# A change to a kernel

A Trainium2 kernel in raw Bass. Each change is traced through the code before it is run; then its result is given, and at the end why.

## The inputs

The reference program's inputs, by name, type and shape:

~~~text
x: float32 [12500, 64]
src: int32 [200000]
dst: int32 [200000]
edge_attr_64: float32 [200000, 64]
edge_attr_64_n2: float32 [200000, 64]
edge_attr_64_n3: float32 [200000, 64]
L0_gnn_Wg1: float32 [64, 64]
L0_gnn_Wl1: float32 [64, 64]
L0_gnn_Ws1: float32 [64, 64]
L0_gnn_b1: float32 [64]
L0_gnn_Wg2: float32 [64, 64]
L0_gnn_Wl2: float32 [64, 64]
L0_gnn_Ws2: float32 [64, 64]
L0_gnn_b2: float32 [64]
L0_gnn_Wgo: float32 [64, 64]
L0_gnn_Wlo: float32 [64, 64]
L0_gnn_Wso: float32 [64, 64]
L0_gnn_bo: float32 [64]
L1_gnn_W1: float32 [64, 192]
L1_gnn_b1: float32 [64]
L1_gnn_W2: float32 [64, 192]
L1_gnn_b2: float32 [64]
~~~

## The kernel

This version passes the check below. Parts that the changes do not touch are left out, as marked.

~~~python
from contextlib import ExitStack
import numpy as np
import concourse.bass as bass
from concourse import mybir
ALU = mybir.AluOpType
ACT = mybir.ActivationFunctionType
AX = mybir.AxisListType
F32 = mybir.dt.float32
BF16 = mybir.dt.bfloat16
FP8 = mybir.dt.float8e4
I32 = mybir.dt.int32
P = 128
D = 64
N = 12500
E = 200000
T = -(-N // P)
N_FULL = N // P
N_LAST = N - N_FULL * P
EPS = 1e-5
K = 4
CHUNKS_MAX = (E + (K - 1) * T * T) // K
NB = 32 * -(-((CHUNKS_MAX + T * (P - 1)) // P) // 32)
MV = 8
NG = NB // MV
NQ = NB // 4
TURN = 16
NI = NB // TURN
ZERO = NB * P
SL = K * P
BIG = 1.0e6
COLS = E // P
REST = E - COLS * P
LANES = 5
STEPS = -(-(COLS + 1) // LANES)
KEYG = -(-(COLS + 1) // P)
KEYC = KEYG * P
PB = 11
PBATCHES = COLS // PB
EF, ET, STF, ONE, LS, LD, ROW = 0, D, 2 * D, 3 * D, 3 * D + 1, 3 * D + 2, 3 * D + 4
FEAT = ONE + 1
HW = 3 * D
GW = K * HW
KW = HW + 1
G1W = K * KW + K
A0 = HW // 2
DEG = A0 + D
F0 = DEG + 1
NW = F0 + FEAT
CLEAR = 16
NT = 7
NGROUPS = T // NT
assert STEPS % 6 == 1 and PBATCHES % 3 == 1 and COLS % PB == 0 and NB % (2 * TURN) == 0 and T % NT == 0
assert NB % CLEAR == 0 and STEPS * LANES <= KEYC
def build(nc, x, src, dst, ef, stf, et, Wg1, Wl1, Ws1, b1, Wg2, Wl2, Ws2, b2, Wgo, Wlo, Wso, bo,
          W1t, c1, W2t, c2, out):
    with ExitStack() as ctx:
        early = ExitStack()
        middle = ExitStack()
        def sb(name, shape, dt=F32):
            return ctx.enter_context(nc.sbuf_tensor(name, shape, dt))
        def sb_early(name, shape, dt=F32):
            return early.enter_context(nc.sbuf_tensor(name, shape, dt))
        def sb_middle(name, shape, dt=F32):
            return middle.enter_context(nc.sbuf_tensor(name, shape, dt))
        def sem(name):
            return ctx.enter_context(nc.semaphore(name))
        table = nc.dram_tensor("by_src", ((NB + 1) * SL, ROW), F32).ap()
        table_chunks = table.rearrange("(c k) w -> c (k w)", k=K)
        gb = nc.dram_tensor("gathered", (P * (NB + 1), GW), BF16).ap()
        gb_v = gb.rearrange("(p b) w -> p (b w)", p=P)
        gb1 = nc.dram_tensor("gathered1", (P * (NB + 1), G1W), BF16).ap()
        gb1_v = gb1.rearrange("(p b) w -> p (b w)", p=P)
        oht_d = {k: nc.dram_tensor(f"oht{k}", (P, NB * SL // 2), BF16).ap() for k in (1, 2)}
        tidrow = nc.dram_tensor("tidrow", (KEYC // LANES + 1, LANES * P), BF16).ap()
        ps = ctx.enter_context(nc.psum_tensor("ps", [P, 8, 512], F32))
# ... lines 76 to 145 left out
        def node_at(at, first, width):
            return node_flat[:, first:T * NW][:, bass.ds(at, width)]
        def parts_at(at):
            return node_flat[:, bass.ds(at, HW // 2)].bitcast(BF16)
# ... lines 150 to 158 left out
        ring1 = sb("ring1", [P, TURN, G1W], BF16)
# ... lines 160 to 172 left out
        def in_tiles(flat, at, w):
            return flat[:, at:at + NT * w].rearrange("p (t k) -> p t k", k=w)
# ... lines 175 to 218 left out
        def chain(dve, ins):
            vcount[0] += 1
            ins.then_inc(s_v, 1)
            dve.wait_ge(s_v, vcount[0])
        class Wide:
            def __init__(self, name, k):
# ... lines 225 to 227 left out
                self.oh = sem(f"{name}_oh")
                self.tr = sem(f"{name}_tr")
                self.oht = sem(f"{name}_oht")
                self.mm = sem(f"{name}_mm")
# ... lines 232 to 252 left out
            def __init__(self, number, k):
                self.k, self.i0, self.q0, self.n0 = k, number * NI, number * NQ, number * NB
                self.o0 = self.i0 + NI
                self.load, self.hc, self.mm, self.out = spread_load, spread_hc, spread_mm, spread_out
                self.g, self.gv = spread_g, spread_gv
# ... lines 258 to 269 left out
            def __init__(self, number, k):
                self.k, self.q0, self.n0 = k, number * NQ, number * NB
                self.f0, self.g0 = number * NQ, 16 * NI + (number + 1) * NI * 64
                self.idx, self.got, self.oh = sum_idx, sum_got[::4], sum_oh
                self.mm, self.red, self.add = sum_mm, sum_red, sum_add
        class Nodes:
            def __init__(self, name, number):
                self.number = number
                self.cat = sem(f"{name}_cat")
                self.tr = sem(f"{name}_tr")
                self.ct = sem(f"{name}_ct")
                self.mm = sem(f"{name}_mm")
                if number < 4:
                    self.neg = sem(f"{name}_neg")
                    self.exp = sem(f"{name}_exp")
                    self.whole = sem(f"{name}_whole")
# ... lines 286 to 290 left out
                if number > 2:
                    self.var = sem(f"{name}_var")
                    self.std = sem(f"{name}_std")
                self.front = sem(f"{name}_front")
                self.v = sem(f"{name}_v")
                self.done = sem(f"{name}_done")
# ... lines 297 to 303 left out
        TAIL_PB = PBATCHES // 3
        block = ctx.enter_context(nc.Block())
        def loop(eng, body):
            body(0, True)
            with eng.Fori(1, NI) as i:
                body(i, False)
        def tiles(k, start, count, engine):
            _, values = nc.values_load_multi_w_load_instructions(
                tile[k][0:1, bass.ds(start, count)], engines=[engine], min_val=0, max_val=(T - 1) * NW,
                skip_runtime_bounds_check_because="a tile's number is below T by construction")
            return values
        ps_t = [ps[:, 2 * u:2 * u + 2, :].rearrange("p a (t k) -> p (a t) k", k=P) for u in range(2)]
        ps_o = [ps[:, 4 + 2 * u:6 + 2 * u, :].rearrange("p a (t k) -> p (a t) k", k=P) for u in range(2)]
        def eight(ap):
            return ap.bitcast(FP8)
        def high(ap):
            return ap.bitcast(BF16)
        @block.sync
        def _(sp):
# ... lines 323 to 352 left out
            def places(s, use):
                sp.dma_start(ppos[:, s, :], pos[:, bass.ds((3 * use + s) * PB, PB)]).then_inc(s_plod[s], 16)
            AHEAD = -(-3 * PB // LANES)
# ... lines 356 to 383 left out
            def blocks(ap, first, count, w):
                return ap[:, bass.ds(first * w, count * w)]
            def together(ap):
                return ap.rearrange("p b w -> p (b w)")
            def wide_by_dst(q):
                def body(i, first):
                    for g in range(4):
                        j, h = 4 * i + g, g % 2
                        sp.wait_ge(q.oht, 4 * j + 4)
                        sp.nop(nofuse=True)
                        sp.dma_start(blocks(oht_d[2], 4 * j, 4, SL // 2), together(oht[:, 4 * h:4 * h + 4, :])).then_inc(
                            q.out[h], 16)
                        sp.wait_ge(q.g, 4 * j + 4)
                        sp.wait_ge(q.gv, 4 * j + 4)
                        sp.nop(nofuse=True)
                        sp.dma_start(blocks(gb1_v, 4 * j, 4, G1W), together(got[:, 4 * h:4 * h + 4, :])).then_inc(
                            q.gout[h], 16)
                loop(sp, body)
# ... lines 402 to 411 left out
                def fetch(j, g):
                    sp.dma_start(together(oht_g[:, 4 * g:4 * g + 4, :]), blocks(oht_d[q.k], 4 * j, 4, SL // 2)).then_inc(
                        q.load[g], 16)
# ... lines 415 to 438 left out
                def fetch(f, u):
                    sp.dma_start(frows[:, u, :, :].rearrange("p k w -> p (k w)"), clears[:, f, :]).then_inc(feat_row[u], 16)
# ... lines 441 to 513 left out
            def offsets(g, c):
                return bass.IndirectOffsetOnAxis(ap=gidx[:, g, c:c + 1], axis=0)
            def wide_by_dst(q):
                pool.wait_ge(s_hpad, 1)
                def body(i, first):
                    for c in range(TURN):
                        b, g = TURN * i + c, c // 4
                        if c % 4 == 0:
                            pool.wait_ge(q.idx, 4 * i + (g + 1))
                        if not first or c > 7:
                            pool.wait_ge(q.mm, b - 7)
                            pool.wait_ge(q.loc, b - 7)
                            pool.wait_ge(q.gv, b - 7)
                        pool.nop(nofuse=True)
                        pool.indirect_dma_start(
                            out=rows[:, c % 8, :, :].rearrange("p k w -> p (k w)"), out_offset=None,
                            in_=table_chunks, in_offset=offsets(g, c % 4)).then_inc(q.row[c], 16)
                loop(pool, body)
# ... lines 532 to 570 left out
        def _(pe):
# ... lines 572 to 578 left out
            def histogram(j, u, first=False):
                pe.wait_ge(s_hoh, j + 1)
                for l in range(LANES):
                    mm = pe.matmul(ps[0:T, 0, 0:T], ohi[:, u, :, l], ohj[:, u, :, l], start=first and l == 0,
                                   stop=False, skip_group_check=True)
                mm.then_inc(s_hmm, 1)
# ... lines 585 to 603 left out
            HB = NB // 2
# ... lines 605 to 646 left out
            def turned(q, b, u, bank, one_hots):
                to = ps[:, bank, :].bitcast(BF16)
                for k in range(K):
                    mm = pe.transpose(to[:, k * P:(k + 1) * P], one_hots[:, :, k], ident_bf[:, :])
                mm.then_inc(q.tr, 1)
            def pick(bank, one_hots, parts):
                for k in range(K):
                    mm = pe.matmul(ps[:, bank + k // 2, k % 2 * HW:(k % 2 + 1) * HW],
                                   eight(one_hots)[:, k * P:(k + 1) * P], parts, start=True, stop=True,
                                   skip_group_check=True)
                return mm
            def feature_sum(bank, one_hots, rows_of):
                for k in range(K):
                    mm = pe.matmul(ps[:, bank, 0:FEAT], one_hots[:, k, :], rows_of[:, k, 0:FEAT], start=k == 0,
                                   stop=k == K - 1)
                return mm
            def wide_by_dst(q):
                def body(i, first):
                    for c in range(TURN):
                        b, u = TURN * i + c, c % 2
                        pe.wait_ge(q.oh, b + 1)
                        if not first or c > 1:
                            pe.wait_ge(q.oht, b - 1)
                        turned(q, b, u, 2 + u, oh[:, c % 4])
                        pe.wait_ge(q.ohf, b + 1)
                        if not first or c > 1:
                            pe.wait_ge(q.add, b - 1)
                        feature_sum(u, ohf[:, u], rows[:, c % 8]).then_inc(q.mm, 1)
                        pe.wait_ge(q.oht, b + 1)
                        pe.wait_ge(q.hc, b + 1)
                        if not first or c > 1:
                            pe.wait_ge(q.g, b - 1)
                            pe.wait_ge(q.gv, b - 1)
                        pe.nop(nofuse=True)
                        pick(4 + 2 * u, oht[:, c % 8, :], hring[:, c % 8, :]).then_inc(q.gmm, 1)
                loop(pe, body)
            def wide_by_src(q):
                def body(i, first):
                    for g in range(4):
                        m, u = 4 * i + g, g % 2
                        pe.wait_ge(q.oh, m + 1)
                        if not first or g > 1:
                            pe.wait_ge(q.oht, m - 1)
                        to = ps[:, 2 * u:2 * u + 2, :].rearrange("p b c -> p (b c)").bitcast(BF16)
                        for e in range(4):
                            for k in range(K):
                                at = (e * K + k) * P
                                mm = pe.transpose(to[:, at:at + P], oh_w[u][:, e, :, k], ident_bf[:, :])
                        mm.then_inc(q.tr, 1)
                        pe.wait_ge(q.got[g], 64 * i + (16 * NI + 64))
                        if not first or g > 1:
                            pe.wait_ge(q.red, m - 1)
                        for e in range(4):
                            for k in range(K):
                                mm = pe.matmul(ps[:, 4 + 2 * u + e // 2, e % 2 * 256:e % 2 * 256 + KW], oh_w[u][:, e, :, k],
                                               ring1[:, 4 * g + e, k * KW:(k + 1) * KW], start=k == 0, stop=k == K - 1,
                                               skip_group_check=True)
                        mm.then_inc(q.mm, 1)
                loop(pe, body)
            def spread(q):
                if q.q0 > 0:
                    pe.wait_ge(feat_add, q.q0)
                def body(i, first):
                    for c in range(TURN):
                        n = TURN * i + (q.n0 + c)
                        if c % 4 == 0:
                            pe.wait_ge(q.load[c // 4], 16 * i + (16 * q.i0 + 16))
                        pe.wait_ge(q.hc, n + 1)
                        if not first or c > 3:
                            pe.wait_ge(q.g, n - 3)
                            pe.wait_ge(q.gv, n - 3)
                        pe.nop(nofuse=True)
                        pick(2 * (c % 4), oht_g[:, c, :], hring[:, c % 8, :]).then_inc(q.mm, 1)
                loop(pe, body)
            def sums(q):
                def body(i, first):
                    for g in range(4):
                        m, f, u = 4 * i + (q.q0 + g), 4 * i + (q.f0 + g), g % 2
                        pe.wait_ge(q.oh, m + 1)
                        pe.wait_ge(q.got[g], 64 * i + (q.g0 + 64))
                        if not first or g > 1:
                            pe.wait_ge(q.red, m - 1)
                        for e in range(4):
                            c = 4 * g + e
                            for k in range(K):
                                mm = pe.matmul(ps[:, 2 * u + e // 2, e % 2 * 256:e % 2 * 256 + HW], ohq[:, c % 8, :, k],
                                               ring[:, c, k * HW:(k + 1) * HW], start=k == 0, stop=k == K - 1,
                                               skip_group_check=True)
                        mm.then_inc(q.mm, 1)
                        pe.wait_ge(feat_ohf, f + 1)
                        pe.wait_ge(feat_row[u], 32 * i + (8 * q.f0 + (g // 2 * 16 + 16)))
                        if q.f0 > 0 or not first or g > 1:
                            pe.wait_ge(feat_add, f - 1)
                        feature_sum(4 + u, fohf[u], frows[:, u]).then_inc(feat_mm, 1)
                loop(pe, body)
            def layer(q):
                w = wts[q.number - 1]
                def turn(i, u):
                    pe.wait_ge(q.cat, i + 1)
                    for t in range(NT):
                        mm = pe.transpose(ps_t[u][:, t, :], cats[u][:, t, :], ident[:, :])
                    mm.then_inc(q.tr, 1)
                def product(i, u):
                    pe.wait_ge(q.ct, i + 1)
                    for t in range(NT):
                        mm = pe.matmul(ps_o[u][:, t, :], catTs[u][:, t, :], w[:, :], start=True, stop=True)
                    mm.then_inc(q.mm, 1)
                turn(0, 0)
                with pe.Fori(0, NGROUPS // 2 - 1) as half:
                    for u in range(2):
                        turn(2 * half + (u + 1), 1 - u)
                        product(2 * half + u, u)
                turn(NGROUPS - 1, 1)
                product(NGROUPS - 2, 0)
                product(NGROUPS - 1, 1)
            def last(q):
                def first_products(i, u):
                    pe.wait_ge(q.cat, i + 1)
                    for t in range(NT):
                        mm = pe.transpose(ps_t[0][:, t, :], cats[u][:, t, :], ident[:, :])
                    mm.then_inc(q.tr, 1)
                    pe.wait_ge(q.cat2, i + 1)
                    for t in range(NT):
                        mm = pe.transpose(ps_t[1][:, t, :], cats2[u][:, t, :], ident[:, :])
                    mm.then_inc(q.tr, 1)
                    pe.wait_ge(q.ct, i * 3 + 2)
                    for t in range(NT):
                        pe.matmul(ps_o[u][:, t, :], catTs[1][:, t, :], w_n2[:, :], start=True, stop=False,
                                  skip_group_check=True)
                        mm = pe.matmul(ps_o[u][:, t, 0:D], catTs[0][:, t, :], w_n1[:, :], start=False, stop=True,
                                       skip_group_check=True)
                    mm.then_inc(q.mm, 1)
                def last_product(i, u):
                    pe.wait_ge(q.cat3, i + 1)
                    for t in range(NT):
                        mm = pe.transpose(ps_t[0][:, t, :], cats[u][:, t, :], ident[:, :])
                    mm.then_inc(q.tr, 1)
                    pe.wait_ge(q.ct, i * 3 + 3)
                    for t in range(NT):
                        mm = pe.matmul(ps_o[u][:, t, 0:D], catTs[0][:, t, :], w_n3[:, :], start=True, stop=True)
                    mm.then_inc(q.mm, 1)
                first_products(0, 0)
                with pe.Fori(0, NGROUPS // 2 - 1) as half:
                    for u in range(2):
                        last_product(2 * half + u, u)
                        first_products(2 * half + (u + 1), 1 - u)
                last_product(NGROUPS - 2, 0)
                first_products(NGROUPS - 1, 1)
                last_product(NGROUPS - 1, 1)
            pe.wait_ge(s_ready, 1)
            wide_by_dst(wide_d)
            pe.wait_ge(wide_d.add, NB)
            pe.wait_ge(wide_d.oht, NB)
            pe.wait_ge(wide_d.g, NB)
            pe.wait_ge(wide_d.gv, NB)
            wide_by_src(wide_s)
            pe.wait_ge(s_wload, 16 * 19)
            layer(node1)
            pe.wait_ge(node1.done, NGROUPS)
            pe.wait_ge(node1.parts, NGROUPS)
            spread(spread2)
            pe.wait_ge(spread2.g, 1 * NB)
            pe.wait_ge(spread2.gv, 1 * NB)
            sums(sum2)
            layer(node2)
            pe.wait_ge(node2.done, NGROUPS)
            pe.wait_ge(node2.parts, NGROUPS)
            spread(spread3)
            pe.wait_ge(spread3.g, 2 * NB)
            pe.wait_ge(spread3.gv, 2 * NB)
            sums(sum3)
            layer(node3)
            pe.wait_ge(node3.done, NGROUPS)
            pe.wait_ge(node3.parts, NGROUPS)
            spread(spread4)
            pe.wait_ge(spread4.g, 3 * NB)
            pe.wait_ge(spread4.gv, 3 * NB)
            sums(sum4)
            pe.wait_ge(sum4.add, 3 * NB)
            spread(spread5)
            pe.wait_ge(spread5.g, 4 * NB)
            pe.wait_ge(spread5.gv, 4 * NB)
            sums(sum5)
            last(node4)
        @block.scalar
        def _(act):
            act.wait_ge(s_const, 1)
            for n, (wg, wl, ws, bb) in enumerate(((Wg1, Wl1, Ws1, b1), (Wg2, Wl2, Ws2, b2), (Wgo, Wlo, Wso, bo))):
                act.dma_start(wts[n][0:D, 0:D], wg).then_inc(s_wload, 16)
                act.dma_start(wts[n][0:D, D:P], ws).then_inc(s_wload, 16)
                act.dma_start(wts[n][D:P, D:P], wl).then_inc(s_wload, 16)
                act.dma_start(bias[n][:, :], bb.unsqueeze(0).to_broadcast([P, D])).then_inc(s_wload, 16)
            act.dma_start(w_n1[:, :], W1t[0:2 * D, :]).then_inc(s_wload, 16)
            act.dma_start(w_n2[0:D, 0:D], W1t[2 * D:3 * D, :]).then_inc(s_wload, 16)
            act.dma_start(w_n2[D:P, D:P], W2t[2 * D:3 * D, :]).then_inc(s_wload, 16)
            act.dma_start(w_n3[:, :], W2t[0:2 * D, :]).then_inc(s_wload, 16)
            act.dma_start(bias_n1[:, :], c1.unsqueeze(0).to_broadcast([P, D])).then_inc(s_wload, 16)
            act.dma_start(bias_n2[:, :], c2.unsqueeze(0).to_broadcast([P, D])).then_inc(s_wload, 16)
            act.dma_start(unit[:, :], stf[0:1, :].to_broadcast([P, D])).then_inc(s_wload, 16)
            def tile_ids(n, u):
                act.dma_start(bc[:, u, :], tidrow[bass.ds(n, 1), :].to_broadcast([P, LANES * P])).then_inc(s_bc[u], 16)
            act.wait_ge(s_tidrow, 16)
            for u in range(3):
                tile_ids(u, u)
            def rank(n, u, first, last=False):
                for l in range(LANES):
                    g = n * LANES + l
# ... lines 854 to 868 left out
            def indices(q, j, g):
                rows_of = move[2] if q is wide_d else gb_row[q.k]
                act.copy(gidx[:, g, :], rows_of[:, bass.ds(4 * j, 4)]).then_inc(q.idx, 1)
            def wide_by_dst(q):
                def place(b, c):
                    act.wait_ge(q.row[c % TURN], b - c % TURN + 16)
                    act.copy(loc[2][:, bass.ds(b * K, K)], rows[:, c % 8, :, LD]).then_inc(q.loc, 1)
                def whole(b, c, first):
                    act.wait_ge(q.oh, b + 1)
                    if not first:
                        act.wait_ge(q.mm, b - 1)
                    act.copy(ohf[:, c % 2], oh[:, c % 4].rearrange("p n k -> p k n")).then_inc(q.ohf, 1)
                def picked(b, c, first):
                    act.wait_ge(q.gmm, b + 1)
                    if not first and c % 4 == 0:
                        act.wait_ge(q.gout[c // 4 % 2], 2 * (b - c % 8))
                    act.copy(got_k[:, c % 8, 0:2, 0:HW], ps[:, 4 + 2 * (c % 2), 0:2 * HW].rearrange("p (k w) -> p k w", w=HW)
                             ).then_inc(q.g, 1)
                def body(i, first, last=False):
                    for c in range(TURN):
                        b, u = TURN * i + c, c % 2
                        act.wait_ge(q.tr, b + 1)
                        if c % 4 == 0 and not (first and c < 8):
                            act.wait_ge(q.out[c // 4 % 2], 2 * (b - c % 8))
                        act.nop(nofuse=True)
                        act.copy(eight(oht[:, c % 8, :]), ps[:, 2 + u, :].bitcast(BF16)[:, 0:SL], saturate=False).then_inc(
                            q.oht, 1)
                        if not first or c > 0:
                            picked(b - 1, (c - 1) % TURN, first and c < 9)
                        if not (last and c > TURN - 4):
                            place(b + 3, c + 3)
                        if not (last and c == TURN - 1):
                            whole(b + 1, c + 1, first and c < 1)
                        if c % 4 == 3 and not last:
                            g = c // 4
                            for e in range(4):
                                act.wait_ge(q.row[4 * g + e], 16 * i + 16)
                            indices(q, 4 * i + (4 + g), g)
                for g in range(4):
                    indices(q, g, g)
                for b in range(3):
                    place(b, b)
                whole(0, 0, True)
                body(0, True)
                with act.Fori(1, NI - 1) as i:
                    body(i, False)
                body(NI - 1, False, True)
                picked(NB - 1, TURN - 1, False)
            def wide_by_src(q):
                def place(i, g):
                    act.wait_ge(q.got[g], 64 * i + (16 * NI + 64))
                    act.copy(loc[1][:, bass.ds(i * (TURN * K) + 4 * K * g, 4 * K)].rearrange("p (e k) -> p e k", k=K),
                             ring1[:, 4 * g:4 * g + 4, K * KW:G1W]).then_inc(q.loc, 1)
                def body(i, first, last=False):
                    for g in range(4):
                        if not (last and g > 1):
                            place(i + (g + 2) // 4, (g + 2) % 4)
                        act.wait_ge(q.tr, 4 * i + (g + 1))
                        if not first:
                            act.wait_ge(q.out[g], 16 * i)
                        act.nop(nofuse=True)
                        act.copy(eight(oht_g[:, 4 * g:4 * g + 4, :].rearrange("p e w -> p (e w)")),
                                 ps[:, 2 * (g % 2):2 * (g % 2) + 2, :].rearrange("p b c -> p (b c)").bitcast(BF16),
                                 saturate=False).then_inc(q.oht, 1)
                        if not last:
                            indices(q, 4 * i + (4 + g), g)
                for g in range(4):
                    indices(q, g, g)
                for g in range(2):
                    place(0, g)
                body(0, True)
                with act.Fori(1, NI - 1) as i:
                    body(i, False)
                body(NI - 1, False, True)
            def spread(q):
                def picked(n, c, first):
                    act.wait_ge(q.mm, n + 1)
                    if not first and c % 4 == 0:
                        act.wait_ge(q.out[c // 4], n - (q.n0 + c) + 16 * q.o0)
                    act.copy(ring[:, c, 0:2 * HW], ps[:, 2 * (c % 4), 0:2 * HW]).then_inc(q.g, 1)
                if q.q0 > 0:
                    act.wait_ge(feat_mm, q.q0)
                def body(i, first):
                    for half in range(2):
                        at = tiles(q.k, TURN * i + 8 * half, 8, mybir.EngineType.Activation)
                        for e in range(8):
                            c = 8 * half + e
                            act.copy(hring[:, e, :], parts_at(at[e])).then_inc(q.hc, 1)
                            if not first or c > 3:
                                picked(TURN * i + (q.n0 + c - 4), (c - 4) % TURN, first)
                loop(act, body)
                for c in range(TURN - 4, TURN):
                    picked(NB - TURN + q.n0 + c, c, False)
            def sums(q):
                def whole(f, u, first):
                    act.wait_ge(feat_oh, f + 1)
                    if not first:
                        act.wait_ge(feat_mm, f - 1)
                    act.copy(fohf[u], foh[u][:, :, :].rearrange("p n k -> p k n")).then_inc(feat_ohf, 1)
                def body(i, first, last=False):
                    for g in range(4):
                        if not last:
                            act.wait_ge(q.got[g], 64 * i + (q.g0 + 64))
                            indices(q, 4 * i + (4 + g), g)
                        if not (last and g > 2):
                            whole(4 * i + (q.f0 + g + 1), (g + 1) % 2, q.f0 == 0 and first and g < 1)
                for g in range(4):
                    indices(q, g, g)
                whole(q.f0, 0, q.f0 == 0)
                body(0, True)
                with act.Fori(1, NI - 1) as i:
                    body(i, False)
                body(NI - 1, False, True)
            def transposed(q, count, u, at):
                act.wait_ge(q.tr, count)
                act.copy(catTs[u][:, 0:4, :], ps_t[at][:, 0:4, :])
                act.copy(catTs[u][:, 4:NT, :], ps_t[at][:, 4:NT, :]).then_inc(q.ct, 1)
            def root(q, i, nm):
                act.wait_ge(q.var, i + 1)
                act.activation(nm[:, :, 2], nm[:, :, 1], ACT.Sqrt).then_inc(q.std, 1)
            def layer(q):
                def group(i, u):
                    ts = bass.ds(i * NT, NT)
                    act.wait_ge(q.neg, i + 1)
                    act.activation(nbs[u], nbs[u], ACT.Exp).then_inc(q.exp, 1)
                    act.activation(acc[:, ts, :], iota_part[:, 0:1].unsqueeze(2).to_broadcast([P, NT, D]), ACT.Copy,
                                   scale=0.0)
                    if q is node3:
                        root(q, i, nms[u])
                    act.wait_ge(q.whole, 2 * i + 1)
                    act.activation(hb[:, ts, 0:D], high(nas[u])[:, :, 1::2], ACT.Copy)
                    act.wait_ge(q.whole, 2 * i + 2)
                    act.activation(hb[:, ts, D:2 * D], high(nbs[u])[:, :, 1::2], ACT.Copy).then_inc(q.parts, 1)
                transposed(q, 1, 0, 0)
                with act.Fori(0, NGROUPS // 2 - 1) as half:
                    for u in range(2):
                        transposed(q, 2 * half + (u + 2), 1 - u, 1 - u)
                        group(2 * half + u, u)
                transposed(q, NGROUPS, 1, 1)
                group(NGROUPS - 2, 0)
                group(NGROUPS - 1, 1)
            def last(q):
                def beside_next(i, u):
                    transposed(q, 3 * i + 3, 0, 0)
                    for c in range(2):
                        transposed(q, 3 * i + (4 + c), c, c)
                    root(q, i, nms[u])
                for c in range(2):
                    transposed(q, 1 + c, c, c)
                with act.Fori(0, NGROUPS // 2 - 1) as half:
                    for u in range(2):
                        beside_next(2 * half + u, u)
                beside_next(NGROUPS - 2, 0)
                transposed(q, 3 * NGROUPS, 0, 0)
                root(q, NGROUPS - 1, nms[1])
            act.wait_ge(s_ready, 1)
            wide_by_dst(wide_d)
            act.wait_ge(wide_d.add, NB)
            for h in range(2):
                act.wait_ge(wide_d.out[h], 16 * (NQ // 2))
                act.wait_ge(wide_d.gout[h], 16 * (NQ // 2))
            wide_by_src(wide_s)
            for g in range(4):
                act.wait_ge(wide_s.out[g], 16 * NI)
            layer(node1)
            spread(spread2)
            sums(sum2)
            layer(node2)
            spread(spread3)
            sums(sum3)
            layer(node3)
            spread(spread4)
            sums(sum4)
            spread(spread5)
            sums(sum5)
            last(node4)
        @block.vector
        def _(dve):
            dve.memset(zeros[:, :], 0.0).then_inc(s_zero, 1)
            for k in "sd":
                dve.memset(keys_i[k][:, KEYG - 1, :], T * P).then_inc(s_pad, 1)
            for wmat in (*wts, w_n2):
                dve.memset(wmat[:, :], 0.0)
            dve.memset(meta[:, :, 0], 1.0)
            dve.memset(meta[:, :, 3], 0.0)
            for k in (1, 2):
                dve.memset(step_to[k][:, T:T + 1], BIG)
            dve.wait_ge(s_iota, 2)
            dve.tensor_copy(iota_part[:, :], iota_part_i[:, :])
            dve.tensor_copy(iota_blk[:, :], iota_row_i[:, :])
            chain(dve, dve.tensor_copy(iota_row[:, :], iota_row_i[:, 0:P]))
            dve.tensor_scalar(iota_slot[:, :], iota_blk[:, :], float(P), iota_part[:, 0:1], ALU.mult, ALU.add)
            dve.tensor_copy(bin_lane[:, :, :], iota_row_i[:, 0:T].unsqueeze(2).to_broadcast([P, T, LANES]))
            dve.tensor_scalar(iota_loc[:, :, :], iota_row[:, :].unsqueeze(2).to_broadcast([P, P, K]), 1.0, None, ALU.add)
            dve.tensor_scalar(ident[:, :], iota_row[:, :], iota_part[:, 0:1], None, ALU.is_equal)
            dve.tensor_scalar(ident_bf[:, :], iota_row[:, :], iota_part[:, 0:1], None, ALU.is_equal)
            dve.tensor_scalar(upper[:, :], iota_row[:, :], iota_part[:, 0:1], None, ALU.is_gt)
            dve.tensor_scalar(upper_bf[:, :], iota_row[:, :], iota_part[:, 0:1], None, ALU.is_gt).then_inc(s_const, 1)
            dve.wait_ge(s_const, 1)
            flat_keys = {k: keys_i[k][:, :, :].rearrange("p g c -> p (g c)") for k in "sd"}
            flat_f = keys_f[:, :, :].rearrange("p g c -> p (g c)")
            dve.wait_ge(s_load["s"], 48)
            dve.tensor_copy(flat_f, flat_keys["s"]).then_inc(s_keyf, 1)
            chain(dve, dve.tensor_scalar(bits[:, :], flat_keys["s"], 7, None, ALU.logical_shift_right))
            dve.tensor_copy(tids[:, :, :].rearrange("p g c -> p (g c)"), bits[:, :]).then_inc(s_tids, 1)
            dve.wait_ge(s_load["d"], 48)
            for n, k in enumerate("sd"):
                dve.wait_ge(s_keyt, n + 1)
                chain(dve, dve.tensor_copy(cols_i[:, :], ps[:, 4 * n:4 * n + 4, :].rearrange("p b c -> p (b c)")[:, 0:KEYC]))
                if n == 0:
                    dve.tensor_copy(flat_f, flat_keys["d"]).then_inc(s_keyf, 1)
                    dve.wait_ge(s_tids, 1)
                chain(dve, dve.tensor_scalar(bits[:, :], cols_i[:, :], P - 1, None, ALU.bitwise_and))
                chain(dve, dve.tensor_scalar(meta[:, :, 1 + n], bits[:, :], 1.0, None, ALU.add))
                chain(dve, dve.tensor_scalar(bits[:, :], cols_i[:, :], 7, None, ALU.logical_shift_right))
                if n == 0:
                    dve.tensor_copy(tid_f[:, :], bits[:, :])
                chain(dve, dve.tensor_copy(tid[k][:, :], bits[:, :]))
            dve.memset(cmp[:, 0, 0, 0:1], 0.0).then_inc(s_meta, 1)
            def bins_of(to, k, n):
                return dve.tensor_tensor(
                    to, tid[k][:, bass.ds(n * LANES, LANES)].unsqueeze(1).to_broadcast([P, T, LANES]),
                    bin_lane[:, :, :], ALU.is_equal)
            def histogram(n, u, first=False):
                if not first:
                    dve.wait_ge(s_hmm, n - 1)
                bins_of(ohi[:, u], "s", n)
                bins_of(ohj[:, u], "d", n).then_inc(s_hoh, 1)
            for u in range(2):
                histogram(u, u, True)
            with dve.Fori(1, STEPS // 2) as m:
# ... lines 1100 to 1137 left out
            HB = NB // 2
# ... lines 1139 to 1195 left out
            def rows_of_gb(chunks, whole, part):
                chain(dve, dve.tensor_scalar(whole, chunks[:, :], 7, None, ALU.logical_shift_right))
                chain(dve, dve.tensor_copy(part, whole))
                chain(dve, dve.tensor_scalar(whole, chunks[:, :], P - 1, None, ALU.bitwise_and))
                chain(dve, dve.scalar_tensor_tensor(chunks[:, :], whole, float(NB + 1), part, ALU.mult, ALU.add))
# ... lines 1201 to 1220 left out
            def one_hots(to, k, b):
                return dve.tensor_tensor(to, loc[k][:, bass.ds(b * K, K)].unsqueeze(1).to_broadcast([P, P, K]),
                                         iota_loc[:, :, :], ALU.is_equal)
            def four_of(bank):
                return ps[:, bank:bank + 2, :].rearrange("p b (h c) -> p (b h) c", c=256)
            def four_one_hots(to, k, m):
                places = loc[k][:, bass.ds(m * (4 * K), 4 * K)].rearrange("p (e k) -> p e k", k=K)
                return dve.tensor_tensor(to, places.unsqueeze(2).to_broadcast([P, 4, P, K]),
                                         iota_loc[:, :, :].unsqueeze(1).to_broadcast([P, 4, P, K]), ALU.is_equal)
            def parts_summed(u, bank):
                return dve.tensor_reduce(red[:, u, :, 0:D], four_of(bank)[:, :, 0:HW].rearrange("p e (a d) -> p e d a", d=D),
                                         AX.X, ALU.add)
            def wide_by_dst(q):
                def ones(b, c):
                    dve.wait_ge(q.loc, b + 1)
                    one_hots(oh[:, c % 4], 2, b).then_inc(q.oh, 1)
                def picked(b, c, first):
                    dve.wait_ge(q.gmm, b + 1)
                    if not first and c % 4 == 0:
                        dve.wait_ge(q.gout[c // 4 % 2], 2 * (b - c % 8))
                    dve.tensor_copy(got[:, c % 8, K * KW:G1W], rows[:, c % 8, :, LS])
                    dve.tensor_copy(got_k[:, c % 8, 2:4, 0:HW], ps[:, 5 + 2 * (c % 2), 0:2 * HW].rearrange("p (k w) -> p k w", w=HW)
                                    ).then_inc(q.gv, 1)
                def body(i, first, last=False):
                    for half in range(2):
                        at = tiles(2, TURN * i + 8 * half, 8, mybir.EngineType.DVE)
                        for e in range(8):
                            c = 8 * half + e
                            b = TURN * i + c
                            dve.tensor_scalar(hring[:, e, :], parts_at(at[e]), 1.0, None, ALU.mult).then_inc(q.hc, 1)
                            if not (last and c > TURN - 3):
                                ones(b + 2, c + 2)
                            if not first or c > 0:
                                picked(b - 1, (c - 1) % TURN, first and c < 9)
                            dve.wait_ge(q.mm, b + 1)
                            if not first or c > 0:
                                dve.wait_ge(q.add, b)
                            to = node_at(at[e], F0, FEAT)
                            dve.tensor_tensor(to, to, ps[:, c % 2, 0:FEAT], ALU.add).then_inc(q.add, 1)
                for b in range(2):
                    ones(b, b)
                body(0, True)
                with dve.Fori(1, NI - 1) as i:
                    body(i, False)
                body(NI - 1, False, True)
                picked(NB - 1, TURN - 1, False)
                dve.wait_ge(q.add, NB)
            def wide_by_src(q):
                def ones(m, u):
                    dve.wait_ge(q.loc, m + 1)
                    four_one_hots(oh_w[u], 1, m).then_inc(q.oh, 1)
# ... lines 1272 to 1306 left out
                def ones(m, g):
                    four_one_hots(ohq[:, 4 * (g % 2):4 * (g % 2) + 4], q.k, m).then_inc(q.oh, 1)
                def features_ones(f, u, first=False):
                    if not first:
                        dve.wait_ge(feat_ohf, f - 1)
                    one_hots(foh[u][:, :, :], 1, f).then_inc(feat_oh, 1)
# ... lines 1313 to 1324 left out
                        dve.wait_ge(q.mm, m + 1)
                        parts_summed(u, 2 * u).then_inc(q.red, 1)
                        if not (last and g > 1):
                            ones(4 * i + (g + 2), g)
                        if not (last and g > 1):
                            features_ones(f + 2, u)
                        dve.wait_ge(q.red, m + 1)
                        for e in range(4):
                            n = TURN * i + (q.n0 + 4 * g + e)
                            if not first or g + e > 0:
                                dve.wait_ge(q.add, n)
                            to = node_at(at[4 * u + e], A0, D)
                            dve.tensor_tensor(to, to, red[:, u, e, 0:D], ALU.add).then_inc(q.add, 1)
                        if not first or g > 0:
                            features(f - 1, 1 - u, at_f[g - 1 if first else g], q.f0 == 0 and first and g == 1)
                for m in range(2):
                    ones(m, m)
                    features_ones(q.f0 + m, m, q.f0 == 0)
                body(0, True)
                with dve.Fori(1, NI - 1) as i:
                    body(i, False)
                body(NI - 1, False, True)
                at_f = tiles(1, q.f0 + NQ - 4, 4, mybir.EngineType.DVE)
                features(q.f0 + NQ - 1, 1, at_f[3], False)
                dve.wait_ge(q.add, NB + q.n0)
                dve.wait_ge(feat_add, q.f0 + NQ)
            def spread_over(ap):
                return ap.unsqueeze(2).to_broadcast([P, NT, D])
            class Steps:
                def __init__(self, signal, i, per):
                    self.chain, self.i, self.per, self.n = signal, i, per, 0
                def __call__(self, ins):
                    self.n += 1
                    ins.then_inc(self.chain, 1)
                    dve.wait_ge(self.chain, self.i * self.per + self.n)
            def upper_half(ap):
                return high(ap)[:, :, 1::2]
            def layernorm(q, step, i, na, nb, nm):
                step(dve.tensor_reduce(nm[:, :, 0], na, AX.X, ALU.add))
                step(dve.tensor_scalar(nm[:, :, 0], nm[:, :, 0], 1.0 / D, None, ALU.mult))
                step(dve.tensor_tensor(na, na, spread_over(nm[:, :, 0]), ALU.subtract))
                step(dve.tensor_tensor(nb, na, na, ALU.mult))
                step(dve.tensor_reduce(nm[:, :, 1], nb, AX.X, ALU.add))
                dve.tensor_scalar(nm[:, :, 1], nm[:, :, 1], 1.0 / D, EPS, ALU.mult, ALU.add).then_inc(q.var, 1)
                dve.wait_ge(q.std, i + 1)
                step(dve.reciprocal(nm[:, :, 3], nm[:, :, 2]))
            def layer(q):
                first_layer = q is node1
                normed = q is node3
                per_front, per_back = (5, 4) if first_layer else (1, 4)
                if normed:
                    per_back = 12
                def front(i, u):
                    cat, nm = cats[u], nms[u]
                    step = Steps(q.front, i, per_front)
                    ts = bass.ds(i * NT, NT)
                    if first_layer:
                        step(dve.tensor_scalar(linked[:, ts], deg[:, ts], 1.0, None, ALU.min))
                        step(dve.tensor_scalar(nm[:, :, 4], deg[:, ts], 1.0, None, ALU.max))
                        step(dve.reciprocal(nm[:, :, 5], nm[:, :, 4]))
                        step(dve.tensor_scalar(inv[:, ts], nm[:, :, 5], 1.0, None, ALU.mult))
                    dve.tensor_tensor(cat[:, :, D:P], acc[:, ts, :], spread_over(inv[:, ts]), ALU.mult)
                    step(dve.tensor_tensor(cat[:, :, 0:D], hb[:, ts, 0:D], hb[:, ts, D:2 * D], ALU.add))
                    dve.tensor_tensor(cat[:, :, 0:D], cat[:, :, 0:D], hb[:, ts, 2 * D:3 * D], ALU.add).then_inc(q.cat, 1)
                    assert step.n == per_front, step.n
                def back(i, u, half, final=False):
                    na, nb, nm, ps = nas[u], nbs[u], nms[u], ps_o[u]
                    step = Steps(q.v, i, per_back)
                    ts = bass.ds(i * NT, NT)
                    dve.wait_ge(q.mm, i + 1)
                    if not isinstance(i, int) or i > 1:
                        dve.wait_ge(q.parts, i - 1)
                    step(dve.tensor_tensor(na, ps[:, 0:NT, 0:D],
                                           bias[q.number - 1][:, :].unsqueeze(1).to_broadcast([P, NT, D]), ALU.add))
                    step(dve.tensor_tensor(nb, ps[:, 0:NT, D:P], spread_over(linked[:, ts]), ALU.mult))
                    step(dve.tensor_tensor(na, na, nb, ALU.add))
                    dve.tensor_scalar(nb, na, 0.0, None, ALU.min).then_inc(q.neg, 1)
                    step(dve.tensor_scalar(na, na, 0.0, -1.0, ALU.max, ALU.add))
                    dve.wait_ge(q.exp, i + 1)
                    if normed:
                        step(dve.tensor_tensor(na, na, nb, ALU.add))
                        dve.wait_ge(s_xres[u], half * 16 + (32 if final and u == 1 else 16))
                        step(dve.tensor_tensor(na, na, xress[u], ALU.add))
                        layernorm(q, step, i, na, nb, nm)
                        dve.tensor_tensor(na, na, spread_over(nm[:, :, 3]), ALU.mult).then_inc(q.whole, 1)
                    else:
                        dve.tensor_tensor(na, na, nb, ALU.add).then_inc(q.whole, 1)
                    dve.wait_ge(q.whole, 2 * i + 1)
                    dve.tensor_tensor(nb, na, upper_half(na), ALU.subtract).then_inc(q.whole, 1)
                    dve.wait_ge(q.whole, 2 * i + 2)
                    dve.tensor_tensor(hb[:, ts, 2 * D:3 * D], nb, upper_half(nb), ALU.subtract).then_inc(q.done, 1)
                    assert step.n == per_back, (step.n, per_back)
                front(0, 0)
                for u in range(2):
                    front(1 + u, 1 - u)
                    back(u, u, 0)
                with dve.Fori(1, NGROUPS // 2 - 1) as half:
                    for u in range(2):
                        front(2 * half + (u + 1), 1 - u)
                        back(2 * half + u, u, half)
                if normed:
                    dve.memset(xress[1][:, NT - 1, :], 0.0).then_inc(s_hpad, 1)
                front(NGROUPS - 1, 1)
                back(NGROUPS - 2, 0, NGROUPS // 2 - 1, True)
                back(NGROUPS - 1, 1, NGROUPS // 2 - 1, True)
                dve.wait_ge(q.done, NGROUPS)
                dve.wait_ge(q.parts, NGROUPS)
            def last(q):
                unit_t = unit[:, :].unsqueeze(1).to_broadcast([P, NT, D])
                def front(i, u):
                    cat, cat2, nb, nm, hs = cats[u], cats2[u], nbs[u], nms[u], hss[u]
                    step = Steps(q.front, i, 7)
                    ts = bass.ds(i * NT, NT)
                    step(dve.tensor_tensor(hs, hb[:, ts, 0:D], hb[:, ts, D:2 * D], ALU.add))
                    step(dve.tensor_tensor(hs, hs, hb[:, ts, 2 * D:3 * D], ALU.add))
                    step(dve.tensor_tensor(cat[:, :, 0:D], acc[:, ts, 0:D], hs, ALU.add))
                    dve.tensor_scalar(cat[:, :, D:P], facc[:, ts, EF:EF + D], 1.0, None, ALU.mult).then_inc(q.cat, 1)
                    step(dve.tensor_scalar(nm[:, :, 4], facc[:, ts, ONE], 1.0, None, ALU.add))
                    step(dve.reciprocal(nm[:, :, 5], nm[:, :, 4]))
                    dve.tensor_tensor(cat2[:, :, 0:D], facc[:, ts, ET:ET + D], unit_t, ALU.add)
                    step(dve.tensor_tensor(nb, facc[:, ts, STF:STF + D], unit_t, ALU.add))
                    dve.tensor_tensor(cat2[:, :, D:P], nb, spread_over(nm[:, :, 5]), ALU.mult).then_inc(q.cat2, 1)
                    dve.wait_ge(q.cat2, i + 1)
                    step(dve.tensor_tensor(nb, bias_n1[:, :].unsqueeze(1).to_broadcast([P, NT, D]),
                                           spread_over(nm[:, :, 4]), ALU.mult))
                    assert step.n == 7, step.n
                def finish(i, u):
                    cat, na, nb, nm, hs, ps = cats[u], nas[u], nbs[u], nms[u], hss[u], ps_o[u]
                    step = Steps(q.v, i, 10)
                    dve.wait_ge(q.mm, i * 2 + 1)
                    step(dve.tensor_tensor(na, ps[:, 0:NT, 0:D], nb, ALU.add))
                    dve.tensor_copy(cat[:, :, D:P], hs)
                    dve.tensor_scalar(cat[:, :, 0:D], na, 0.0, None, ALU.max).then_inc(q.cat3, 1)
                    dve.wait_ge(q.cat3, i + 1)
                    dve.wait_ge(q.mm, i * 2 + 2)
                    step(dve.tensor_tensor(na, ps[:, 0:NT, 0:D],
                                           bias_n2[:, :].unsqueeze(1).to_broadcast([P, NT, D]), ALU.add))
                    step(dve.tensor_tensor(na, na, ps[:, 0:NT, D:P], ALU.add))
                    step(dve.tensor_tensor(na, na, hs, ALU.add))
                    layernorm(q, step, i, na, nb, nm)
                    assert step.n == 10, step.n
                    dve.tensor_tensor(facc[:, bass.ds(i * NT, NT), 0:D], na, spread_over(nm[:, :, 3]),
                                      ALU.mult).then_inc(q.done, 1)
                front(0, 0)
                for u in range(2):
                    front(u + 1, 1 - u)
                    finish(u, u)
                with dve.Fori(1, NGROUPS // 2 - 1) as half:
                    for u in range(2):
                        front(2 * half + (u + 1), 1 - u)
                        finish(2 * half + u, u)
                front(NGROUPS - 1, 1)
                finish(NGROUPS - 2, 0)
                finish(NGROUPS - 1, 1)
            wide_by_dst(wide_d)
            for h in range(2):
                dve.wait_ge(wide_d.out[h], 16 * (NQ // 2))
                dve.wait_ge(wide_d.gout[h], 16 * (NQ // 2))
            dve.wait_ge(wide_d.idx, NQ)
            spare = frows[:, :, :, :].rearrange("p u k w -> p (u k w)")
            rows_of_gb(move[2], spare[:, 0:NB].bitcast(I32), spare[:, NB:2 * NB])
            wide_by_src(wide_s)
            dve.wait_ge(s_wload, 16 * 19)
            for g in range(4):
                dve.wait_ge(wide_s.out[g], 16 * NI)
            layer(node1)
            spread(spread2)
            sums(sum2)
            layer(node2)
            spread(spread3)
            sums(sum3)
            layer(node3)
            spread(spread4)
            sums(sum4)
            spread(spread5)
            sums(sum5)
            last(node4)
_INS = ["x", "src", "dst", "edge_attr_64", "edge_attr_64_n2", "edge_attr_64_n3",
        "L0_gnn_Wg1", "L0_gnn_Wl1", "L0_gnn_Ws1", "L0_gnn_b1", "L0_gnn_Wg2", "L0_gnn_Wl2", "L0_gnn_Ws2", "L0_gnn_b2",
        "L0_gnn_Wgo", "L0_gnn_Wlo", "L0_gnn_Wso", "L0_gnn_bo", "L1_gnn_W1", "L1_gnn_b1", "L1_gnn_W2", "L1_gnn_b2"]
def kernel(**inputs):
    import concourse.bacc as bacc
    from concourse.bass_utils import run_bass_kernel_spmd
    nc = bacc.Bacc("TRN2", target_bir_lowering=False, num_devices=1)
    arrays, args = {}, []
    for name in _INS:
        a = np.asarray(inputs[name])
        if name in ("L1_gnn_W1", "L1_gnn_W2"):
            a = a.T
        a = np.ascontiguousarray(a)
        arrays[f"in_{name}"] = a
        args.append(nc.dram_tensor(f"in_{name}", a.shape, mybir.dt.from_np(a.dtype), kind="ExternalInput").ap())
    args.append(nc.dram_tensor("out_x", (N, D), F32, kind="ExternalOutput").ap())
    build(nc, *args)
    r = run_bass_kernel_spmd(nc, [arrays], core_ids=[0])
    return r.results[0]["out_x"]
~~~

## The check

Each version is built for the chip and then run in the instruction-level simulator with its race detector on. The run must end, and the outputs must be finite and agree with the reference within bounds. A version can fail by a data race, a semaphore race, a deadlock, NaN or inf, wrong values, a read of memory that it has not written, or a refusal by the build. The simulator fills memory that was never written with NaN and refuses most reads of bytes that still belong to an earlier tile. The race detector takes semaphore waits and drains, with what follows from them, as order. Queue order serves between TensorE's matmuls and transposes, except in the row-tile case below; on another engine it does not order a compute instruction's write after an earlier compute instruction's read, whatever the distance. It also counts as data races, when nothing orders them, two engines on one PSUM bank and 32-partition quadrant, reads included; two matmuls from different row tiles of one tiling mode into one bank and quadrant; and two Pool instructions in which different Q7 cores both read or both write the same 16 partitions, the cores being counted from each operand's start partition. A wait on an engine's compute instruction covers its earlier compute instructions. Most reads of SBUF or PSUM bytes last written under another tensor's name are refused, padding included.

## Change 1, to the kernel above

~~~diff
--- before.py
+++ after.py
@@ -999,12 +999,12 @@
                     act.activation(hb[:, ts, 0:D], high(nas[u])[:, :, 1::2], ACT.Copy)
                     act.wait_ge(q.whole, 2 * i + 2)
                     act.activation(hb[:, ts, D:2 * D], high(nbs[u])[:, :, 1::2], ACT.Copy).then_inc(q.parts, 1)
-                transposed(q, 1, 0, 0)
+                for u in range(2):
+                    transposed(q, u + 1, u, u)
                 with act.Fori(0, NGROUPS // 2 - 1) as half:
                     for u in range(2):
-                        transposed(q, 2 * half + (u + 2), 1 - u, 1 - u)
+                        transposed(q, 2 * half + (u + 3), u, u)
                         group(2 * half + u, u)
-                transposed(q, NGROUPS, 1, 1)
                 group(NGROUPS - 2, 0)
                 group(NGROUPS - 1, 1)
             def last(q):
@@ -1414,17 +1414,17 @@
                     dve.wait_ge(q.whole, 2 * i + 2)
                     dve.tensor_tensor(hb[:, ts, 2 * D:3 * D], nb, upper_half(nb), ALU.subtract).then_inc(q.done, 1)
                     assert step.n == per_back, (step.n, per_back)
-                front(0, 0)
                 for u in range(2):
-                    front(1 + u, 1 - u)
+                    front(u, u)
+                for u in range(2):
+                    front(2 + u, u)
                     back(u, u, 0)
                 with dve.Fori(1, NGROUPS // 2 - 1) as half:
                     for u in range(2):
-                        front(2 * half + (u + 1), 1 - u)
+                        front(2 * half + (u + 2), u)
                         back(2 * half + u, u, half)
                 if normed:
                     dve.memset(xress[1][:, NT - 1, :], 0.0).then_inc(s_hpad, 1)
-                front(NGROUPS - 1, 1)
                 back(NGROUPS - 2, 0, NGROUPS // 2 - 1, True)
                 back(NGROUPS - 1, 1, NGROUPS // 2 - 1, True)
                 dve.wait_ge(q.done, NGROUPS)
@@ -1448,13 +1448,15 @@
                     step(dve.tensor_tensor(nb, bias_n1[:, :].unsqueeze(1).to_broadcast([P, NT, D]),
                                            spread_over(nm[:, :, 4]), ALU.mult))
                     assert step.n == 7, step.n
-                def finish(i, u):
+                def finish(i, u, ahead=True):
                     cat, na, nb, nm, hs, ps = cats[u], nas[u], nbs[u], nms[u], hss[u], ps_o[u]
                     step = Steps(q.v, i, 10)
                     dve.wait_ge(q.mm, i * 2 + 1)
                     step(dve.tensor_tensor(na, ps[:, 0:NT, 0:D], nb, ALU.add))
                     dve.tensor_copy(cat[:, :, D:P], hs)
                     dve.tensor_scalar(cat[:, :, 0:D], na, 0.0, None, ALU.max).then_inc(q.cat3, 1)
+                    if ahead:
+                        front(i + 1, 1 - u)
                     dve.wait_ge(q.cat3, i + 1)
                     dve.wait_ge(q.mm, i * 2 + 2)
                     step(dve.tensor_tensor(na, ps[:, 0:NT, 0:D],
@@ -1467,15 +1469,12 @@
                                       ALU.mult).then_inc(q.done, 1)
                 front(0, 0)
                 for u in range(2):
-                    front(u + 1, 1 - u)
                     finish(u, u)
                 with dve.Fori(1, NGROUPS // 2 - 1) as half:
                     for u in range(2):
-                        front(2 * half + (u + 1), 1 - u)
                         finish(2 * half + u, u)
-                front(NGROUPS - 1, 1)
                 finish(NGROUPS - 2, 0)
-                finish(NGROUPS - 1, 1)
+                finish(NGROUPS - 1, 1, False)
             wide_by_dst(wide_d)
             for h in range(2):
                 dve.wait_ge(wide_d.out[h], 16 * (NQ // 2))
~~~

### Trace

1. The hunks, in order.
 - Hunk 1, scalar `layer`: the prologue takes groups 0 and 1. The loop calls `transposed(q, 2 * half + (u + 3), u, u)`, and the call after the loop goes. It touches `catTs`, `ps_t`, `q.tr`, `q.ct`.
 - Hunk 2, vector `layer`: `front` runs two groups ahead of `back` instead of one. It touches `cats`, `nms`, `inv`, `linked`, `q.cat`, `q.front`.
 - Hunk 3, vector `last`: `finish` gains `ahead` and calls `front(i + 1, 1 - u)` after the `q.cat3` increment. It touches `cats`, `cats2`, `nbs`, `nms`, `hss`.
 - Hunk 4: the separate `front` calls of `last` after `front(0, 0)` go, and the final `finish` passes False.

2. Hunk 1, counts. N = 12500 gives T = 98, NT = 7, NGROUPS = 14, and `Fori(0, 6)`. The prologue waits for `q.tr` 1 and 2. Trip half=0 waits for 3 and 4, half=3 for 9 and 10, half=5 for 13 and 14. That makes 14 calls, and `q.ct` ends at 14. With i = 2*half+u, the copy is for group i+2, whose parity is u, so slot u is right. The count closes.

3. Hunk 1, is `catTs[u]` overwritten while `product(i, u)` reads it? The new copy waits for `q.tr` >= i+3, which comes from `turn(i+2)`. The tensor engine runs `turn(i+1)`, `product(i)`, `turn(i+2)`. The Trainium skill's TensorE page states that matmuls start and end in program order, so the tick of `turn(i+2)` follows the reads of `product(i)`. No overlap here.

4. Hunk 1, `ps_t`: `turn(i+2, u)` rewrites what ACT read for group i. Before it the tensor engine passes `pe.wait_ge(q.ct, i + 1)` in `product(i)`, and that tick is on the second copy of `transposed` for group i. A wait on that instruction also covers the first copy. Closed by that wait.

5. Is there a cycle of waits? ACT's copy for group i+2 stands before `group(i)`. It needs `turn(i+2)`, which needs `q.cat` >= i+3 from `front(i+2)`. The vector engine issues `front(i+2)` before `back(i)`, so it does not depend on `q.neg` from `back(i)`. `product(i)` needs `q.ct` >= i+1, given earlier. `back(i)` waits for `q.parts` >= i-1, from `group(i-2)`, whose preceding ACT copy needs only `front(i)`. For i=0 and 1 there is no such wait. At the end, `group(12)` and `group(13)` need `back(12)` and `back(13)`, which need products 12 and 13 and the 14 copies. Everything moves forward, so this gives no deadlock.

6. Hunk 2, loop trips: is `cats[u]` free when `front(i+2, u)` writes it? Its reader is `turn(i, u)`, through `pe.transpose(ps_t[u][:, t, :], cats[u][:, t, :], ident[:, :])`. The last tensor wait before that front is in `back(i-1)`: `dve.wait_ge(q.mm, i + 1)` with i-1 in place of i, so `q.mm` >= i, from `product(i-1)`. Tensor order is `turn(i)`, then `product(i-1)`, so the wait covers `turn(i)`. At half=1, `front(4, 0)` follows `back(1)`, which waited for `q.mm` >= 2 from `product(1)`, after `turn(2)`. At half=5, `front(12, 0)` follows `back(9)`, with `q.mm` >= 10 from `product(9)`, after `turn(10)`. The steady state is ordered.

7. Hunk 2, prologue by hand. The vector order is now `front(0, 0)`, `front(1, 1)`, `front(2, 0)`, `back(0, 0, 0)`, `front(3, 1)`, `back(1, 1, 0)`.
 - `front(3, 1)` follows `back(0)`, with `q.mm` >= 1 from `product(0)`, after `turn(1)`. Ordered.
 - `front(2, 0)` follows no `back` of this layer. What orders its writes of `cats[0]` after `turn(0, 0)`?

8. The lines of `front`: `dve.tensor_tensor(cat[:, :, D:P], acc[:, ts, :], spread_over(inv[:, ts]), ALU.mult)`, then the stepped add into `cat[:, :, 0:D]`, then the add with `.then_inc(q.cat, 1)`. The only waits are in `Steps.__call__`: `dve.wait_ge(self.chain, self.i * self.per + self.n)` on `q.front`, which the vector engine itself increments. For node1, `front(2)` waits for `q.front` 11 to 15; these are its own ticks. No line waits for `q.tr`, `q.ct` or `q.mm`.

9. The reader: `turn(0, 0)` passes `pe.wait_ge(q.cat, i + 1)` once `q.cat` is 1, then makes seven transposes out of `cats[0]`, ticking `q.tr` after the seventh. `front(0)`'s tick orders that read after the first write. Nothing runs back from the read to the vector engine before `front(2)`. The vector waits ahead of the layer concern `s_wload` and `wide_s.out`, both before `turn(0)`; in later layers they concern the preceding phase. The Trainium skill's overview says the engines run in parallel and synchronise only by semaphores. So the read of `cats[0]` by `turn(0)` and its rewrite by `front(2)` are unordered.

10. Did the old order have this gap? It ran `front(0, 0)`, `front(1, 1)`, `back(0)`, `front(2, 0)`. There `back(0)` waited for `q.mm` >= 1, from `product(0)`, behind `turn(0)`. The removed place of `front(2)` carried that wait, and the new one precedes it. The gap appears first in node1 and again in node2 and node3.

11. Hunk 2, remaining accesses. In node1 `front(i+2)` writes `nms[u]` columns 4 and 5, which a non-normed `back` does not use. ACT's clearing of `acc` in `group(i)` covers only group i, whose `front` has finished before `q.cat`. The `xress[1]` memset still stands after `back(11)` and before `back(12)`. These add no fault.

12. Hunks 3 and 4: `front(i+1, 1-u)` writes `cats[1-u]`, last read by `last_product(i-1)`. `finish(i-1)` waited for `q.mm` >= 2i, and that product's increment follows the transposes. `hss` and `nbs` of slot 1-u were last used under `q.v` steps of `finish(i-1)`. Calls give fronts 1 and 2 in the prologue, 3 to 12 in the loop, and 13 from `finish(12)`. `last_product(i)` needs `q.cat3`, ticked before the new front, so no cycle arises. Each `Steps` object keeps its own count, 7 and 10.

13. Weighing: the two-ahead layer is ordered from `front(3)` on, and `last` is sound. `front(2, 0)` in the first `layer` overwrites `cats[0]` with no order after the tensor engine's transposes of group 0. The missing order holds on every schedule, and wrong values would depend on timing. The forecast is a data race on `cats[0]` in node1.

Verdict before the run: it fails with a data race (chance of passing: 3 in 100).

### Result

The version failed with a data race.

~~~text
RaceCondition: Single-core race (core 0)
WRITE(ring1) without proper synchronization with prior op READ(ring1) which is PE instruction #18273, but this WRITE is only synchronized with PE instructions through #18272.
Prior Instruction I-5051 :  PE Matmult wait:S[node1_cat]>=1 out=[dt.float32@ps_set:[[4096, 128], [1, 128]]] in=[dt.float32@ident_set:[[128, 128], [1, 128]], dt.float32@ring1_set:[[6208, 128], [1, 128]]] start_tensor_calc=True stop_tensor_calc=True is_transpose=True tile_size=(128, 128) tile_position=(0, 0) 
Current Instruction I-14399 : DVE TensorTensor wait:S[node1_front]>=14 out=[dt.float32@ring1_set+64:[[6208, 128], [128, 7], [1, 64]]] in=[dt.float32@node_set+5052:[[34692, 128], [354, 7], [1, 64]], dt.float32@inv_set+14:[[98, 128], [1, 7], [0, 64]]] op=AluOpType.mult 
~~~

## Trying a fix

Step 9 found it: `node1_front` >= 14 and `inv_set+14` mark `front(2)`; PE read #18273 is `turn(0)`. Wait on `q.tr` before `front(2)`. Same slip: `product(13)` rewrites `ps_o[1]`, while `front(13)` now precedes `back(11)`'s reads; wait on `q.neg` >= 12.

~~~diff
--- before.py
+++ after.py
@@ -759,4 +759,5 @@
                 turn(NGROUPS - 1, 1)
                 product(NGROUPS - 2, 0)
+                pe.wait_ge(q.neg, NGROUPS - 2)
                 product(NGROUPS - 1, 1)
             def last(q):
@@ -1417,4 +1418,5 @@
                 for u in range(2):
                     front(u, u)
+                dve.wait_ge(q.tr, 1)
                 for u in range(2):
                     front(2 + u, u)
~~~

`q.tr` >= 1 covers all seven transposes of group 0. `q.neg` >= 12 follows both PSUM reads of `back(11)`; earlier products are ordered because `turn(i+3)` waits for `front(i+3)`, which follows `back(i)`. Neither wait makes a cycle: `turn(0)` needs only `front(0)`, and `back(11)` needs `product(11)` and `group(9)`. Both semaphores are per layer, with no count changed. The left-out loading of `xress` is the main remaining risk. Chance of passing: 88 in 100.

The patched version passed the check.

The run confirms that the patched version passes; it was not run on a chip, and no run tested the `q.neg` wait alone. The patch cures, keeping the two-ahead order and giving up overlap of `front(2)` with `turn(0)`. "`turn(0)` needs only `front(0)`" is false: in node1 the tensor engine first passes `pe.wait_ge(s_wload, 16 * 19)`. That adds no cycle.

## Why change 1 failed

The checker decides: a write by another engine needs semaphore waits that order it, directly or through other engines, after the earlier read. Before the change, `q.mm` in `back(0)` protected `cats[0]`. For `ps_o[1]`, `front(13)` stood behind `back(11)`, so `q.cat` >= 14 ordered `product(13)`; moved ahead, it covers only `back(10)`. A chip would be exposed too: the overview skill page says engines synchronise only through semaphores. Corruption would depend on timing.

The trace in hindsight. The forecast was right, and steps 7 to 9 decided it.

Step 13 is false in "the two-ahead layer is ordered from `front(3)` on". `product(13)` follows `turn(13)`, and the `q.ct` >= 14 that it waits for comes from an ACT copy placed after `group(10)` and before `group(11)`. Neither covers `back(11)`'s reads of `ps_o[1]`. No step tested `ps_o`. No message showed this gap; it follows from the code, and the patched version closes it.

Step 5 is too narrow in saying that the ACT copy before `group(i-2)` "needs only `front(i)`". The copy waits for `turn(i)`, which stands behind `product(i-2)` and so behind that product's wait for `q.ct` >= i-1. The earlier copies give that count, so no cycle follows and the step's conclusion stands.

The passing run supports step 12 on `last` and step 5 on deadlock. The recurrence in node2 and node3 (step 10) was not reached in the failing version.

To carry over. When a producer is moved one more stage ahead across a two-slot buffer, recheck, for the first and last trips separately, which wait used to cover the slot's reader. Check the consumer's output slots too, since they may have been ordered only through the producer's old place.
